# A change to a kernel

A Trainium2 kernel in raw Bass. Each change is traced through the code before it is run; then its result is given, and at the end why.

## The inputs

From the reference program:

~~~python
kernel_name = 'mk_conv_attn_hybrid_d2_conv_nchw128_1d9f73'
~~~

The reference program's inputs, by name, type and shape:

~~~text
x: float32 [4, 128, 64, 64]
L0_conv_pe: float32 [4096, 128]
L0_conv_norm_g: float32 [128]
L0_conv_norm_b: float32 [128]
L0_conv_conv1_w: float32 [128, 1, 3, 3]
L0_conv_conv1_b: float32 [128]
L0_conv_ca1_w: float32 [32, 128]
L0_conv_ca2_w: float32 [128, 32]
L0_conv_conv2_w: float32 [128, 1, 3, 3]
L0_conv_conv2_b: float32 [128]
L0_conv_head_w: float32 [1, 128]
L0_conv_head_b: float32 [1]
L0_conv_in_proj_w: float32 [512, 128]
L0_conv_conv1d_w: float32 [256, 4]
L0_conv_conv1d_b: float32 [256]
L0_conv_x_proj_w: float32 [40, 256]
L0_conv_dt_proj_w: float32 [256, 8]
L0_conv_dt_proj_b: float32 [256]
L0_conv_A_log: float32 [256, 16]
L0_conv_D: float32 [256]
L0_conv_out_proj_w: float32 [128, 256]
L1_attn_W_qkv: float32 [128, 384]
L1_attn_W_out: float32 [128, 128]
L1_attn_b_out: float32 [128]
L1_ffn_router_w: float32 [128, 8]
L1_ffn_router_b: float32 [8]
L1_ffn_expert_w: float32 [8, 128, 128]
L1_ffn_expert_b: float32 [8, 128]
~~~

## The kernel

This version passes the check below. Parts that the changes do not touch are left out, as marked.

~~~python
import numpy as np
import concourse.bass as bass
from concourse import mybir
from contextlib import ExitStack
F32, BF16, F16, I32 = mybir.dt.float32, mybir.dt.bfloat16, mybir.dt.float16, mybir.dt.int32
ALU, ACT, AX = mybir.AluOpType, mybir.ActivationFunctionType, mybir.AxisListType
B, C, H, W = 4, 128, 64, 64
L = H * W
PS = 4
NP_ = (H // PS) * (W // PS)
TT = NP_ // 128
OFF = PS * PS
NT = TT * OFF
DI, DS, DR, DC = 2 * C, 16, C // 16, 4
HD = DI // 128
CH = 512
NCH = L // CH
# ... lines 18 to 31 left out
class Kernel:
    def __init__(self, nc, ctx, ins, out, batches=B):
# ... lines 34 to 40 left out
        self.wz = sb("wz", [128, DI])
        self.wx = sb("wx", [128, DI])
        self.taps = sb("taps", [128, HD, DC])
        self.xpw = sb("xpw", [128, HD, 128])
# ... lines 45 to 89 left out
    def bank(self, n, cols=CH, at=0):
        return self.ps[:, n * CH + at:n * CH + at + cols]
# ... lines 92 to 102 left out
def setup(k):
# ... lines 104 to 115 left out
    pieces.append((k.wx[:, :], w["in_projT"][:, 0:DI]))
    pieces.append((k.wz[:, :], w["in_projT"][:, DI:2 * DI]))
# ... lines 118 to 127 left out
    for g in range(3):
        for h in range(HD):
            late.append((k.xpw[:, h, 32 * g:32 * g + 32], w["x_projT"][h * 128:(h + 1) * 128, DR:DR + 2 * DS]))
    for h in range(HD):
        late.append((k.xpw[:, h, 96:96 + DR], w["x_projT"][h * 128:(h + 1) * 128, 0:DR]))
# ... lines 133 to 137 left out
    with nc.Block() as block:
        @block.sync
        def _(sp):
            sp.sem_inc(k.sem("stored"), 32)
# ... lines 142 to 182 left out
        def _(dve):
            for t in (k.hwin[:, :], k.xpw[:, :, :], k.dtw[:, :], k.expb[:, :, :], k.small[:, :], k.routw[:, :]):
# ... lines 185 to 196 left out
def score_and_sort(k, b):
# ... lines 198 to 203 left out
    S = k.small
# ... lines 205 to 233 left out
    with nc.Block() as block:
# ... lines 235 to 244 left out
        def _(pool):
# ... lines 246 to 249 left out
            for t in range(TT):
                for y in range(PS):
                    pool.tensor_scalar(patch_tiles(xp, t, y), patch_order(x, t, y), gm, rstd, ALU.subtract, ALU.mult)\
                        .then_inc(k.sem("patches_ready"), 1)
        @block.vector
        def _(dve):
            step = Chain(dve, vch)
            for n in range(2):
                for t in range(PT):
                    dve.tensor_scalar(diag[:, n, t, :], k.ident[:, :], k.convw[:, n, t:t + 1], None, ALU.mult).then_inc(diag_s, 1)
# ... lines 260 to 263 left out
            dve.scalar_tensor_tensor(g2[:, 1:2], mv[:, 0:1], mv[:, 0:1], mv[:, 1:2], ALU.mult, ALU.add).then_inc(gn_in, 1)
            dve.wait_ge(gn_sum, 1)
            step(dve.tensor_copy(gm, k.bank(0, 1)))
            step(dve.tensor_tensor(t0, gm, gm, ALU.mult))
            step(dve.tensor_tensor(t0, k.bank(0, 1, 1), t0, ALU.subtract))
            dve.tensor_scalar(t0, t0, 1e-5, None, ALU.add).then_inc(gn_var, 1)
            dve.wait_ge(gn_std, 1)
            step(dve.reciprocal(rstd, rstd))
            step(dve.tensor_tensor(t1, rstd, rstd, ALU.mult))
            step(dve.tensor_tensor(t1, t1, t0, ALU.mult))
            step(dve.tensor_scalar(t1, t1, -0.5, 1.5, ALU.mult, ALU.add))
            step(dve.tensor_tensor(rstd, rstd, t1, ALU.mult))
            dve.wait_ge(border, 4)
            dve.tensor_scalar(inner[0], x.rearrange("p (h w) -> p h w", w=W), gm, rstd, ALU.subtract, ALU.mult).then_inc(xn, 1)
            def taps(i, g):
                dve.wait_ge(conv, NG * i + g + 1)
                for j in range(PT, 9):
                    if j > PT:
                        dve.wait_ge(taps_s, (NG * i + g) * (9 - PT) + (j - PT))
                    ins = dve.scalar_tensor_tensor(group(feat, g), tap(i, g, j), k.convw[:, i, j:j + 1],
                                                   group(k.ps, pair(i, g)) if j == PT else group(feat, g), ALU.mult, ALU.add)
# ... lines 285 to 290 left out
            step(dve.scalar_tensor_tensor(rows[1], rows[0], -1.0 / C, rows[0], ALU.mult, ALU.mult))
            dve.tensor_tensor(rows[1], k.bank(7), rows[1], ALU.add).then_inc(pv, 1)
# ... lines 293 to 295 left out
            dve.tensor_scalar(ctot, ctot, 1.0 / L, None, ALU.mult).then_inc(csm, 1)
# ... lines 297 to 302 left out
            for g in range(NT // 4):
                dve.wait_ge(tr, g + 1)
                dve.tensor_tensor(xt[:, g * CH:(g + 1) * CH], k.bank(token_bank[g]), pe_t[:, g * CH:(g + 1) * CH], ALU.add)\
# ... lines 306 to 313 left out
            dve.tensor_scalar(rs, tmv[:, :, 1], 1e-5, None, ALU.add).then_inc(xtr, 1)
            dve.wait_ge(sigs, 2)
            step(dve.tensor_scalar(rows[3], rows[3], 0.3, None, ALU.mult))
            step(dve.scalar_tensor_tensor(rows[4], rows[2], 0.7, rows[3], ALU.mult, ALU.add))
# ... lines 318 to 320 left out
            dve.scalar_tensor_tensor(bd, rows[0][:, 0:32].unsqueeze(1).broadcast_to([128, NCH, 32]), 1.0 / OFF,
                                     k.rowmask[:, :, :], ALU.mult, ALU.mult).then_inc(bd_s, 1)
            dve.wait_ge(std, 1)
            step(dve.reciprocal(rs, rs))
            for i in range(NT):
                dve.tensor_scalar(xt[:, i * 128:(i + 1) * 128], xt[:, i * 128:(i + 1) * 128], tmv[:, i, 0:1], rs[:, i:i + 1],
                                  ALU.subtract, ALU.mult).then_inc(nrm, 1)
            dve.wait_ge(bc, 1)
            step(dve.tensor_copy(smb, k.bank(3, NP_)))
            for t in range(TT):
                step(dve.scalar_tensor_tensor(junk[:, 0:128], smb[:, 128 * t:128 * t + 128], 1.0, k.ident[:, :],
                                              ALU.mult, ALU.mult, accum_out=colv[:, t:t + 1]))
                step(dve.scalar_tensor_tensor(junk, smb, colv[:, t:t + 1], k.lower[:, t, :], ALU.is_equal, ALU.mult))
                step(dve.scalar_tensor_tensor(junk, smb, colv[:, t:t + 1], junk, ALU.is_gt, ALU.add,
# ... lines 335 to 427 left out
            for o in range(0, OFF, 2):
                if o == OFF - 2:
                    pe.wait_ge(k.sem("permt_ready"), 1)
                for oo in (o, o + 1):
                    for t in range(TT):
                        last = pe.matmul(k.bank(o // 2, NP_, (oo % 2) * NP_), xt[:, (t * OFF + oo) * 128:(t * OFF + oo + 1) * 128],
                                         k.perm[:, t, :], start=t == 0, stop=t == TT - 1)
                last.then_inc(pmm, 1)
    k.clear()
XC_AT, SZ_AT, DBC_AT, XI_AT = 0, 8192, 16384, 20480
STEPS_AT = 33792
def halves(t):
    return t.rearrange("p (h n) -> p h n", h=HD)
class Steps:
    def __init__(self, k, dt_banks):
        self.k, self.dt_banks = k, dt_banks
        at = [STEPS_AT]
        def take(cols):
            at[0] += cols
            return k.at(at[0] - cols, cols)
        self.dt, self.u = [take(HD * CH) for _ in range(2)], [take(HD * CH) for _ in range(2)]
        self.ab, self.onep, self.rx = take(HD * CH), take(HD * CH), take(HD * CH)
        self.rest = self.onep[:, 0:CH]
        self.pieces = [take(CH // 2).bitcast(BF16) for _ in range(2)]
        self.end = at[0]
        self.dbc = k.at(DBC_AT, L)
        self.xc = k.at(XC_AT, HD * L).rearrange("p (h n) -> p h n", h=HD)
        (self.dt_mm, self.ab_s, self.e_s, self.w_s, self.q_s, self.ln_s, self.rx_s, self.l1_s, self.dt_s, self.hi_s, self.mid_s,
         self.r_s, self.pc_s) = (k.sem(n) for n in (
             "dt_mm", "dt_abs", "dt_exp", "dt_onep", "dt_rest", "dt_ln", "dt_relu", "log1p", "dt_ready", "high_ready",
             "middle_ready", "remainder", "pieces_ready"))
    def credit_first(self, eng):
        for s, n in ((self.dt_mm, HD), (self.ab_s, 2), (self.e_s, 1), (self.w_s, 1), (self.q_s, 1), (self.ln_s, 1), (self.rx_s, 2),
                     (self.l1_s, 1), (self.dt_s, 2), (self.hi_s, 1), (self.mid_s, 1), (self.r_s, 1), (self.pc_s, 1)):
            eng.sem_inc(s, n)
    def tensor_dt(self, pe, c, h):
        k = self.k
        pe.matmul(k.bank(self.dt_banks[h]), k.dtw[:, h * 128:(h + 1) * 128], self.dbc[:, cols_of(c)], start=True, stop=True)\
            .then_inc(self.dt_mm, 1)
    def scalar_abs(self, act, c, h):
        k = self.k
        act.wait_ge(self.dt_mm, c * HD + (h + 1))
        bank, bias = k.bank(self.dt_banks[h]), k.cols[:, C_DTB + h:C_DTB + h + 1]
        act.activation(halves(self.ab)[:, h, :], bank, ACT.Abs, bias=bias).then_inc(self.ab_s, 1)
        act.activation(halves(self.rx)[:, h, :], bank, ACT.Relu, bias=bias).then_inc(self.rx_s, 1)
    def scalar_exp(self, act, c):
        act.wait_ge(self.ab_s, c * 2 + 2)
        act.activation(self.ab, self.ab, ACT.Exp, scale=-1.0).then_inc(self.e_s, 1)
    def scalar_one_plus(self, act, c):
        act.wait_ge(self.e_s, c + 1)
        act.wait_ge(self.pc_s, c + 1)
        act.activation(self.onep, self.ab, ACT.Identity, bias=self.k.cols[:, C_ONE:C_ONE + 1]).then_inc(self.w_s, 1)
    def scalar_log(self, act, c):
        act.wait_ge(self.q_s, c + 1)
        act.activation(self.onep, self.onep, ACT.Ln).then_inc(self.ln_s, 1)
    def scalar_high(self, act, c, q):
        act.activation(self.pieces[q][0:96, :], self.dbc[0:96, cols_of(c)], ACT.Copy).then_inc(self.hi_s, 1)
    def scalar_middle(self, act, c, q):
        act.wait_ge(self.r_s, c + 1)
        act.activation(self.pieces[q][0:64, :], self.rest[0:64, :], ACT.Copy).then_inc(self.mid_s, 1)
    def vector_rounding(self, dve, c):
        dve.wait_ge(self.w_s, c + 1)
        dve.scalar_tensor_tensor(self.ab, self.onep, 1.0, self.ab, ALU.subtract, ALU.subtract).then_inc(self.q_s, 1)
    def pool_wait(self, pool, sem, value):
        pool.wait_ge(sem, value)
        pool.sem_inc(self.k.sem("pool_waits_met"), 1)
    def pool_remainder(self, pool, c, q):
        self.pool_wait(pool, self.hi_s, c + 1)
        pool.tensor_tensor(self.rest[0:64, :], self.dbc[0:64, cols_of(c)], self.pieces[q][0:64, :], ALU.subtract).then_inc(self.r_s, 1)
    def pool_low(self, pool, c, q):
        self.pool_wait(pool, self.mid_s, c + 1)
        pool.tensor_tensor(self.pieces[q][0:32, :], self.rest[0:32, :], self.pieces[q][0:32, :], ALU.subtract).then_inc(self.pc_s, 1)
    def pool_softplus(self, pool, c, q, part):
        if part == 0:
            self.pool_wait(pool, self.ln_s, c + 1)
            pool.tensor_tensor(self.onep, self.onep, self.ab, ALU.subtract).then_inc(self.l1_s, 1)
        if part == 1:
            self.pool_wait(pool, self.l1_s, c + 1)
            self.pool_wait(pool, self.rx_s, c * 2 + 2)
            pool.tensor_tensor(self.dt[q], self.onep, self.rx, ALU.add).then_inc(self.dt_s, 1)
# ... lines 508 to 515 stand in the diff
    sz = k.at(SZ_AT, HD * L).rearrange("p (h n) -> p h n", h=HD)
    dbc = k.at(DBC_AT, L)
    xi = k.at(XI_AT, HD * (DC - 1 + L)).rearrange("p (h n) -> p h n", h=HD)
    xi_mm, z_mm, xp_mm, xi_ev, z_ev, xp_ev, tap_s, xc_s = (k.sem(n) for n in (
        "xi_mm", "z_mm", "xproj_mm", "xi_ready", "z_ready", "dbc_ready", "taps_added", "xc_ready"))
    with nc.Block() as block:
        @block.tensor
# ... lines 523 to 557 stand in the diff
                    act.activation(xc[:, h, cols_of(c)], xc[:, h, cols_of(c)], ACT.Silu,
                                   bias=k.cols[:, C_CB + h:C_CB + h + 1]).then_inc(xc_s, 1)
# ... lines 560 to 601 stand in the diff
                        if t == 0:
                            dve.tensor_scalar(out, src, w, None, ALU.mult).then_inc(tap_s, 1)
                        else:
                            dve.wait_ge(tap_s, c * (HD * DC) + (HD * (t - 1) + h + 1))
# ... lines 606 to 626 stand in the diff
def scan(k):
    nc = k.nc
    B_BANK, C_BANK, DA_BANK, Y_BANK = 0, 1, 2, 6
    steps = Steps(k, (C_BANK, C_BANK))
    xc = steps.xc
    sz = k.at(SZ_AT, HD * L).rearrange("p (h n) -> p h n", h=HD)
    low = [k.at(a, HD * CH) for a in range(DBC_AT + L, STEPS_AT, HD * CH)]
    dbx, hb, g = low[0:2], low[2:6], low[6:10]
    cs = [low[10 + i // 2][:, (i % 2) * CH:(i % 2 + 1) * CH] for i in range(4)]
    assert steps.end <= ARENA
    dt, u, pieces, dt_s, rx_s, pc_s = steps.dt, steps.u, steps.pieces, steps.dt_s, steps.rx_s, steps.pc_s
    b_mm, c_mm, y_mm, da_s, dbx_s, sc_s, hl_s, hc_s, cs_s, fin_s = (k.sem(n) for n in (
        "b_mm", "c_mm", "y_mm", "da_ready", "dbx_ready", "scan_done", "hlast_saved", "hc_ready", "c_copied", "chunk_done"))
    def da(s, h):
        return k.bank(DA_BANK + HD * (s % 2) + h)
    def chunks(body, eng):
        for q in range(2):
            body(q, q, True)
        with eng.Fori(1, NCH // 2 - 1) as cc:
            for q in range(2):
                body(cc * 2 + q, q, True)
        body(NCH - 2, 0, True)
        body(NCH - 1, 1, False)
    def first(c):
        return isinstance(c, int) and c == 0
    with nc.Block() as block:
        @block.tensor
        def _(pe):
            def total(c, s):
                pe.wait_ge(hc_s, c * DS + (s + 5))
                if s == 0:
                    pe.wait_ge(fin_s, c + 1)
                    for h in range(HD):
                        pe.matmul(k.bank(Y_BANK + h), k.dmat[:, h, :], xc[:, h, cols_of(c)], start=True, stop=False)
                for h in range(HD):
                    last = pe.matmul(k.bank(Y_BANK + h), k.ident[:, :], halves(g[s % 4])[:, h, :], start=False, stop=s == DS - 1)
                last.then_inc(y_mm, 1)
            def body(c, q, more):
                pe.wait_ge(pc_s, c + 1)
                for s in range(DS):
                    n = c * DS + s
                    pe.wait_ge(dbx_s, n + 1)
                    pe.matmul(k.bank(B_BANK), k.sel[:, s, :], pieces[q], start=True, stop=True).then_inc(b_mm, 1)
                    pe.wait_ge(cs_s, n + 1)
                    if more and 1 <= s <= HD:
                        pe.wait_ge(rx_s, c * HD + (s + HD))
                    pe.matmul(k.bank(C_BANK), k.sel[:, DS + s, :], pieces[q], start=True, stop=True).then_inc(c_mm, 1)
                    if s >= 4:
                        total(c, s - 4)
                    elif not first(c):
                        total(c - 1, s - 4 + DS)
                    if more and s < HD:
                        pe.wait_ge(cs_s, n + 2)
                        steps.tensor_dt(pe, c + 1, s)
            chunks(body, pe)
            for s in range(DS - 4, DS):
                total(NCH - 1, s)
        @block.scalar
        def _(act):
            def body(c, q, more):
                act.wait_ge(dt_s, c * 2 + 1)
                for s in range(DS):
                    n = c * DS + s
                    for h in range(HD):
                        act.wait_ge(sc_s, c * (2 * DS) + (2 * s + h + 5))
                        act.activation(da(s, h), halves(dt[q])[:, h, :], ACT.Exp, scale=k.amat[:, h, s:s + 1]).then_inc(da_s, 1)
                    act.wait_ge(c_mm, n + 1)
                    act.wait_ge(hc_s, n + 1)
                    act.activation(cs[s % 4], k.bank(C_BANK), ACT.Copy).then_inc(cs_s, 1)
                    if more and s == 0:
                        steps.scalar_high(act, c + 1, 1 - q)
                    if more and s < HD:
                        steps.scalar_abs(act, c + 1, s)
                    if more and s == 2:
                        steps.scalar_exp(act, c + 1)
                    if more and s == 3:
                        steps.scalar_middle(act, c + 1, 1 - q)
                    if more and s == 7:
                        steps.scalar_one_plus(act, c + 1)
                    if more and s == 10:
                        steps.scalar_log(act, c + 1)
            chunks(body, act)
        @block.gpsimd
        def _(pool):
            def wait(sem, value):
                steps.pool_wait(pool, sem, value)
            def body(c, q, more):
                for s in range(DS):
                    wait(sc_s, c * (2 * DS) + (2 * s + 2 + 8))
                    pool.tensor_copy(k.hlast[:, s, :, :], halves(hb[s % 4])[:, :, CH - 1:CH]).then_inc(hl_s, 1)
                    wait(cs_s, c * DS + (s + 2))
                    wait(y_mm, c * DS + (s + 1))
                    pool.tensor_tensor(halves(g[s % 4]), halves(hb[s % 4]), cs[s % 4].unsqueeze(1).broadcast_to([128, HD, CH]),
                                       ALU.mult).then_inc(hc_s, 1)
                    if more and s == 0:
                        steps.pool_remainder(pool, c + 1, 1 - q)
                    if more and s == 5:
                        steps.pool_low(pool, c + 1, 1 - q)
                    if more and s in (10, 11, 12):
                        steps.pool_softplus(pool, c + 1, 1 - q, (10, 11, 12).index(s))
            pool.memset(k.hlast[:, :, :, :], 0.0).then_inc(k.sem("h_zero"), 1)
            pool.wait_ge(k.sem("h_zero"), 1)
            pool.sem_inc(hl_s, DS)
            pool.sem_inc(hc_s, 4)
            chunks(body, pool)
        @block.vector
        def _(dve):
            def inject(c, q, s):
                if s == 0:
                    dve.wait_ge(dt_s, c * 2 + 2)
                dve.wait_ge(b_mm, c * DS + (s + 1))
                dve.wait_ge(sc_s, c * (2 * DS) + (2 * s + 6))
                dve.tensor_tensor(halves(dbx[s % 2]), halves(u[q]), k.bank(B_BANK).unsqueeze(1).broadcast_to([128, HD, CH]),
                                  ALU.mult).then_inc(dbx_s, 1)
            def finish(c):
                dve.wait_ge(y_mm, c * DS + (DS + 4))
                dve.tensor_tensor(sz[:, :, cols_of(c)], k.bank(Y_BANK, 2 * CH).rearrange("p (h n) -> p h n", h=HD), sz[:, :, cols_of(c)],
                                  ALU.mult).then_inc(fin_s, 1)
            def body(c, q, more):
                inject(c, q, 0)
                for s in range(DS):
                    n = c * DS + s
                    dve.wait_ge(hl_s, n + (DS - 3))
                    dve.wait_ge(hc_s, n + 1)
                    dve.wait_ge(dbx_s, n + 2)
                    for h in range(HD):
                        dve.wait_ge(da_s, c * (2 * DS) + (2 * s + h + 1))
                        dve.tensor_tensor_scan(halves(hb[s % 4])[:, h, :], da(s, h), halves(dbx[s % 2])[:, h, :],
                                               k.hlast[:, s, h, :], ALU.mult, ALU.add).then_inc(sc_s, 1)
                        if h == 0 and s < DS - 1:
                            inject(c, q, s + 1)
                    if more and s == 8:
                        steps.vector_rounding(dve, c + 1)
                    if s == 2 and not first(c):
                        finish(c - 1)
            dve.sem_inc(dbx_s, 1)
            dve.sem_inc(cs_s, 1)
            dve.sem_inc(sc_s, 8)
            dve.sem_inc(fin_s, 1)
            dve.sem_inc(y_mm, 4)
            steps.credit_first(dve)
            chunks(body, dve)
# ... lines 769 to 771 left out
def unsort(k, b):
# ... lines 773 to 777 left out
    with nc.Block() as block:
# ... lines 779 to 810 left out
        def _(act):
            for g in range(0, NT // 4):
                act.wait_ge(o_mm, g + 1)
                act.activation(om[:, g * CH:(g + 1) * CH], k.bank(g), ACT.Copy).then_inc(o_ev, 1)
# ... lines 815 to 827 left out
def normalize(k, dve, act, tn_at, x_at, eps):
    x, tn = k.at(x_at, L), k.at(tn_at, L)
    S = k.small
# ... lines 831 to 841 left out
    dve.tensor_scalar(rs, mv[:, :, 1], eps, None, ALU.add).then_inc(var_s, 1)
# ... lines 843 to 845 left out
    for i in range(NT):
        dve.tensor_scalar(tn[:, i * 128:(i + 1) * 128], x[:, i * 128:(i + 1) * 128], mv[:, i, 0:1], rs[:, i:i + 1],
                          ALU.subtract, ALU.mult).then_inc(tn_s, 1)
# ... lines 849 to 851 left out
S_MV, S_SSQ, S_MAX, S_SC, S_U, S_PART, S_WARM = 0, 100, 102, 104, 106, 112, 149
# ... lines 853 to 859 left out
def qkv(k):
# ... lines 861 to 870 left out
    S = k.small
    ssq, mx, sc, u = (S[:, a:a + n] for a, n in ((S_SSQ, 2), (S_MAX, 2), (S_SC, 2), (S_U, 1)))
    part = S[:, S_PART:S_PART + 4 * NCH].rearrange("p (w m c) -> p w m c", w=2, m=2)
# ... lines 874 to 877 left out
    with nc.Block() as block:
# ... lines 879 to 908 left out
        def _(act):
# ... lines 910 to 913 left out
            for g in range(NG):
                act.wait_ge(tr, g + 1)
                act.activation(tnt[:, g * CH:(g + 1) * CH], k.bank(g), ACT.Copy).then_inc(tr_ev, 1)
            for m in (K_, Q_):
                for c in range(NCH):
                    act.wait_ge(mm, m * NCH + c + 1)
                    act.activation(full[m][:, c * CH:(c + 1) * CH], k.bank(c), ACT.Copy).then_inc(kept, 1)
                    act.activation(square[m][:, c * CH:(c + 1) * CH], k.bank(c), ACT.Square,
                                   accum_out=part[:, 0, m, c:c + 1]).then_inc(sq_s, 1)
# ... lines 923 to 925 left out
            for g in range(NG):
                act.wait_ge(vmm, g + 1)
                act.activation(v[:, g * CH:(g + 1) * CH], k.bank(g), ACT.Copy).then_inc(vev, 1)
            act.wait_ge(split_s, 3)
            for h in range(HEADS):
                act.wait_ge(q0_mm, h + 1)
                act.activation(qstack[:, h, 0:CH], k.bank(h), ACT.Copy).then_inc(k.sem("q0_stacked"), 1)
        @block.vector
        def _(dve):
            normalize(k, dve, None, TN_AT, T_AT, 1e-5)
            step = Chain(dve, k.sem("v_chain"))
            def split(m, a, b):
                step(dve.tensor_scalar(hi[m][:, a:b], full[m][:, a:b], sc[:, m:m + 1], None, ALU.mult))
                dve.scalar_tensor_tensor(lo[m][:, a:b], full[m][:, a:b], sc[:, m:m + 1], hi[m][:, a:b], ALU.mult, ALU.subtract)\
                    .then_inc(split_s, 1)
            for m in (K_, Q_):
                for c in range(NCH):
                    dve.wait_ge(sq_s, m * NCH + c + 1)
                    dve.reduce_max(part[:, 1, m, c:c + 1], square[m][:, c * CH:(c + 1) * CH], axis=AX.X).then_inc(k.sem("maxima"), 1)
                dve.wait_ge(k.sem("maxima"), (m + 1) * NCH)
                dve.reduce_sum(ssq[:, m:m + 1], part[:, 0, m, :], axis=AX.X).then_inc(ss_s, 1)
                step(dve.reduce_max(mx[:, m:m + 1], part[:, 1, m, :], axis=AX.X))
# ... lines 948 to 951 left out
                step(dve.scalar_tensor_tensor(x, x, s, s, ALU.mult, ALU.mult))
                step(dve.tensor_scalar(s, s, SPLIT, None, ALU.mult))
# ... lines 954 to 959 left out
            dve.tensor_tensor(u, mx[:, 0:1], mx[:, 1:2], ALU.mult).then_inc(root_s, 1)
# ... lines 961 to 970 left out
def attend(k):
# ... lines 972 to 985 left out
        before, p = (0, p + NPAIR) if p < 0 else (NA, p)
        return c * NA + (before + sum(i // 2 not in direct for i in range(p + 1)))
    def tensor(pe):
# ... lines 989 to 1007 left out
        def body(c, queries, first):
            for j in range(NJ):
                for a in range(2):
                    p = 2 * j + a
                    pe.wait_ge(exp_s, c * NPAIR + (p + (2 if p in (1, NPAIR - 1) else 1)))
                    for e in range(2):
                        h = 2 * a + e
                        for t in range(4):
                            last = pe.matmul(k.ps[32 * t:32 * t + 32, (2 * group[p] + e) * CH:(2 * group[p] + e + 1) * CH],
                                             ks[:, h, j * 128 + 32 * t:j * 128 + 32 * t + 32], queries[:, h, :],
                                             start=True, stop=True, tile_position=(0, 32 * t))
                    last.then_inc(s_mm, 1)
                    if p == 1 and not first:
                        weigh(c - 1, NJ - 1)
                    if p == 2 and not first:
                        finish(c - 1)
                if j in (3, 4):
                    weigh(c, 2 * j - 6)
                    weigh(c, 2 * j - 5)
                if j >= 5:
                    weigh(c, j - 1)
        def staged(c, i, n):
            pe.wait_ge(staged_s[i], n * 16)
            body(c, q_now[i], False)
        body(0, qs[:, :, 0:CH], True)
        with pe.Fori(0, NCH // 2 - 1) as cc:
# ... lines 1034 to 1038 left out
    def scalar(act):
        act.sem_inc(exp_s, 3)
        k.ready_table(act, ACT.Exp, 1)
        with act.Fori(0, NCH) as c:
# ... lines 1043 to 1047 left out
    def vector(dve):
        dve.sem_inc(pv_s, 4)
        dve.sem_inc(acc_s, NA)
        dve.sem_inc(norm_s, 1)
        with dve.Fori(0, NCH) as c:
            for p in range(NPAIR):
# ... lines 1054 to 1058 left out
                else:
                    dve.wait_ge(acc_s, summed(c, p) - 2)
                    dve.tensor_tensor(acc[p % 2], acc[p % 2], probs[p % 8], ALU.add).then_inc(acc_s, 1)
# ... lines 1062 to 1065 left out
            dve.tensor_tensor(ao[:, bass.ds(c * CH, CH)], k.bank(O), rl, ALU.mult).then_inc(norm_s, 1)
    return tensor, scalar, vector
def attend_guarded(k):
# ... lines 1069 to 1080 left out
    def tensor(pe):
# ... lines 1082 to 1089 left out
        with pe.Fori(0, NCH) as c:
# ... lines 1091 to 1118 left out
    def scalar(act):
        with act.Fori(0, NCH) as c:
# ... lines 1121 to 1123 left out
    def vector(dve):
        dve.sem_inc(mb_s, 1)
        dve.sem_inc(shift_s, 3)
        dve.sem_inc(pv_s, 2)
        dve.sem_inc(norm_s, 1)
        with dve.Fori(0, NCH) as c:
            for r in range(NR):
# ... lines 1131 to 1134 left out
                dve.tensor_scalar(diag, k.ident[:, :], mcol, None, ALU.mult).then_inc(diag_s, 1)
# ... lines 1136 to 1138 left out
            def add(p):
# ... lines 1140 to 1142 left out
                else:
                    dve.wait_ge(acc_s, c * NPAIR + (p - 1))
                    dve.tensor_tensor(acc[p % 2], acc[p % 2], probs[p % 4], ALU.add).then_inc(acc_s, 1)
            for p in range(NPAIR):
# ... lines 1147 to 1151 left out
                dve.tensor_tensor(probs[p % 4].rearrange("p (e n) -> p e n", e=2),
                                  k.bank(2 * (p % 3), 2 * CH).rearrange("p (e n) -> p e n", e=2),
                                  mb[:, 2 * a:2 * a + 2, :], ALU.subtract).then_inc(shift_s, 1)
                if p >= 1:
                    add(p - 1)
            add(NPAIR - 1)
# ... lines 1158 to 1161 left out
            dve.tensor_tensor(ao[:, bass.ds(c * CH, CH)], k.bank(O), rl, ALU.mult).then_inc(norm_s, 1)
            dve.wait_ge(norm_s, c + 2)
    return tensor, scalar, vector
def attention_out(k):
# ... lines 1166 to 1168 left out
    with nc.Block() as block:
        @block.tensor
        def _(pe):
            for c in range(NCH):
                pe.matmul(k.bank(c), k.wout[:, :], ao[:, cols_of(c)], start=True, stop=True).then_inc(o_mm, 1)
# ... lines 1174 to 1180 left out
        def _(act):
            for c in range(NCH):
                act.wait_ge(o_mm, c + 1)
                act.activation(ot[:, cols_of(c)], k.bank(c), ACT.Identity, bias=k.cols[:, C_BO:C_BO + 1]).then_inc(o_ev, 1)
        @block.vector
        def _(dve):
            for g in range(NT // 4):
                dve.wait_ge(t_mm, g + 1)
                dve.tensor_tensor(t1[:, g * CH:(g + 1) * CH], t1[:, g * CH:(g + 1) * CH], k.bank(g), ALU.add).then_inc(t_s, 1)
# ... lines 1190 to 1192 left out
def attention(k):
    guarded, bounded = attend_guarded(k), attend(k)
    with k.nc.Block() as block:
        @block.sync
        def _(sp):
# ... lines 1198 to 1201 left out
            for c in range(1, NCH):
                if c >= 3:
                    sp.wait_ge(k.sem("scores_mm"), (c - 1) * 2 * (L // 128))
                sp.dma_start(staged_queries(k)[c % 2], qs[:, :, cols_of(c)]).then_inc(staged_s[c % 2], 16)
# ... lines 1206 to 1233 left out
def ffn(k, b):
# ... lines 1235 to 1255 left out
        before = HE + NE * (step - 1)
# ... lines 1257 to 1259 left out
    with nc.Block() as block:
        @block.tensor
        def _(pe):
# ... lines 1263 to 1267 left out
            for a in range(2):
                pe.wait_ge(tr_ev, 4 * a + 4)
                for q in range(4):
                    last = pe.matmul(k.bank(a)[32 * q:32 * q + 32, :], k.routw[:, :], tnt[:, cols_of(4 * a + q)],
# ... lines 1272 to 1309 left out
        def _(act):
            normalize(k, None, act, TN_AT, T_AT, 1e-5)
            for g in range(NG):
                act.wait_ge(tr, g + 1)
                act.activation(tnt[:, g * CH:(g + 1) * CH], k.bank(g), ACT.Copy).then_inc(tr_ev, 1)
            for a in range(2):
                act.wait_ge(k.sem("logits_t"), a + 1)
                act.activation(lt[:, a * CH:(a + 1) * CH], k.bank(a), ACT.Copy).then_inc(k.sem("logits_kept"), 1)
# ... lines 1318 to 1320 left out
            act.activation(gt, k.bank(0, 2 * CH), ACT.Copy).then_inc(gte, 1)
            for g in range(NG):
                act.wait_ge(fm, g + 1)
                act.activation(patch_order(img, g // PS, g % PS), k.bank(FINAL_BANK + g % 2).rearrange("p (x h w) -> p x h w", x=PS, w=W // PS),
                               ACT.Copy).then_inc(fe, 1)
# ... lines 1326 to 1329 left out
        def _(dve):
# ... lines 1331 to 1338 left out
            step(dve.tensor_tensor(tmp, tmp, k.rtb[:, :].unsqueeze(1).broadcast_to([128, NT, NE]), ALU.add))
            step(dve.reduce_max(m1, tmp, axis=AX.X))
            dve.tensor_tensor(tmp, tmp, spread(m1), ALU.subtract).then_inc(lc, 1)
            dve.wait_ge(ex_s, 1)
            order = k.rank8[:, :].unsqueeze(1).broadcast_to([128, NT, NE])
            def first_max(src, top, onehot):
                step(dve.reduce_max(top, src, axis=AX.X))
                step(dve.tensor_tensor(c1, src, spread(top), ALU.is_equal))
                step(dve.tensor_tensor(c1, c1, order, ALU.mult))
# ... lines 1348 to 1350 left out
            step(dve.scalar_tensor_tensor(e2, oh1, -4.0, ex, ALU.mult, ALU.add))
            first_max(e2, m2, oh2)
            step(dve.tensor_tensor(den, m1, m2, ALU.add))
            step(dve.reciprocal(den, den))
            step(dve.tensor_tensor(gate, oh1, oh2, ALU.add))
            step(dve.tensor_tensor(gate, gate, ex, ALU.mult))
            step(dve.tensor_tensor(gate, gate, spread(den), ALU.mult))
            dve.wait_ge(gz, 1)
            dve.tensor_copy(gpad[:, :, 0:NE], gate).then_inc(gp, 1)
            def add_expert(i, hb, e):
# ... lines 1361 to 1365 left out
                dve.scalar_tensor_tensor(tile, k.bank(expert_bank(i, hb), C, e * C), gate[:, i, hb * HE + e:hb * HE + e + 1], tile,
                                         ALU.mult, ALU.add).then_inc(added, 1)
# ... lines 1368 to 1383 left out
def program(nc, ins, out):
    with ExitStack() as ctx:
        k = Kernel(nc, ctx, ins, out)
        setup(k)
        with nc.Fori(0, B) as b:
# ... lines 1389 to 1417 left out
~~~

## The check

Each version is built for the chip and then run in the instruction-level simulator with its race detector on. The run must end, and the outputs must be finite and agree with the reference within bounds. A version can fail by a data race, a semaphore race, a deadlock, NaN or inf, wrong values, a read of memory that it has not written, or a refusal by the build. The simulator fills memory that was never written with NaN and refuses most reads of bytes that still belong to an earlier tile.

## Change 1, to the kernel above

~~~diff
--- before.py
+++ after.py
@@ -508,8 +508,17 @@
         if part == 2:
             self.pool_wait(pool, self.dt_s, c * 2 + 1)
             pool.tensor_tensor(halves(self.u[q]), halves(self.dt[q]), self.xc[:, :, cols_of(c)], ALU.mult).then_inc(self.dt_s, 1)
+    def vector_softplus(self, dve, c, q):
+        dve.wait_ge(self.ln_s, c + 1)
+        dve.tensor_tensor(self.onep, self.onep, self.ab, ALU.subtract).then_inc(self.l1_s, 1)
+        dve.wait_ge(self.l1_s, c + 1)
+        dve.wait_ge(self.rx_s, c * 2 + 2)
+        dve.tensor_tensor(self.dt[q], self.onep, self.rx, ALU.add).then_inc(self.dt_s, 1)
+        dve.wait_ge(self.dt_s, c * 2 + 1)
+        dve.tensor_tensor(halves(self.u[q]), halves(self.dt[q]), self.xc[:, :, cols_of(c)], ALU.mult).then_inc(self.dt_s, 1)
 def project(k):
-    steps = Steps(k, (5, 6))
+    XI_BANK, Z_BANK, XP_BANK, DT_BANK = 0, 4, 6, 7
+    steps = Steps(k, (DT_BANK, DT_BANK))
     nc = k.nc
     x1 = k.at(X1_AT, L)
     xc = k.at(XC_AT, HD * L).rearrange("p (h n) -> p h n", h=HD)
@@ -523,35 +532,44 @@
         def _(pe):
             def xproj(c):
                 pe.wait_ge(xc_s, c * HD + HD)
-                pe.wait_ge(xp_ev, c + 1)
+                if c >= 1:
+                    pe.wait_ge(xp_ev, c)
                 for h in range(HD):
-                    last = pe.matmul(k.bank(4), k.xpw[:, h, :], xc[:, h, cols_of(c)], start=h == 0, stop=h == HD - 1)
+                    last = pe.matmul(k.bank(XP_BANK), k.xpw[:, h, :], xc[:, h, cols_of(c)], start=h == 0, stop=h == HD - 1)
                 last.then_inc(xp_mm, 1)
-            def inproj(c):
+            def inproj_x(c):
                 for h in range(HD):
-                    pe.wait_ge(xi_ev, c * HD + (h + 1))
-                    pe.matmul(k.bank(h), k.wx[:, h * 128:(h + 1) * 128], x1[:, cols_of(c)], start=True, stop=True).then_inc(xi_mm, 1)
+                    if c >= 2:
+                        pe.wait_ge(xi_ev, (c - 2) * HD + h + 1)
+                    pe.matmul(k.bank(XI_BANK + HD * (c % 2) + h), k.wx[:, h * 128:(h + 1) * 128], x1[:, cols_of(c)],
+                              start=True, stop=True).then_inc(xi_mm, 1)
+            def inproj_z(c):
                 for h in range(HD):
-                    pe.wait_ge(z_ev, c * HD + (h + 1))
-                    pe.matmul(k.bank(2 + h), k.wz[:, h * 128:(h + 1) * 128], x1[:, cols_of(c)], start=True, stop=True).then_inc(z_mm, 1)
-            inproj(0)
-            for c in range(1, 4):
-                inproj(c)
-                xproj(c - 1)
-                if c == 2:
-                    pe.wait_ge(xp_ev, 2)
+                    if c >= 1:
+                        pe.wait_ge(z_ev, (c - 1) * HD + h + 1)
+                    pe.matmul(k.bank(Z_BANK + h), k.wz[:, h * 128:(h + 1) * 128], x1[:, cols_of(c)], start=True, stop=True).then_inc(z_mm, 1)
+            inproj_x(0)
+            inproj_x(1)
+            inproj_z(0)
+            for c in range(2, NCH):
+                inproj_x(c)
+                inproj_z(c - 1)
+                xproj(c - 2)
+                if c == 3:
+                    pe.wait_ge(xp_ev, 1)
                     for h in range(HD):
+                        if h:
+                            pe.wait_ge(steps.rx_s, h)
                         steps.tensor_dt(pe, 0, h)
-            with pe.Fori(4, NCH) as c:
-                inproj(c)
-                xproj(c - 1)
+            inproj_z(NCH - 1)
+            xproj(NCH - 2)
             xproj(NCH - 1)
         @block.scalar
         def _(act):
             def keep_xi(c):
                 for h in range(HD):
                     act.wait_ge(xi_mm, c * HD + (h + 1))
-                    act.activation(xi[:, h, cols_of(c, CH, DC - 1)], k.bank(h), ACT.Copy).then_inc(xi_ev, 1)
+                    act.activation(xi[:, h, cols_of(c, CH, DC - 1)], k.bank(XI_BANK + HD * (c % 2) + h), ACT.Copy).then_inc(xi_ev, 1)
             def silu_x(c):
                 for h in range(HD):
                     act.wait_ge(tap_s, c * (HD * DC) + (HD * (DC - 1) + h + 1))
@@ -560,42 +578,47 @@
             def silu_z(c):
                 for h in range(HD):
                     act.wait_ge(z_mm, c * HD + (h + 1))
-                    act.activation(sz[:, h, cols_of(c)], k.bank(2 + h), ACT.Silu).then_inc(z_ev, 1)
+                    act.activation(sz[:, h, cols_of(c)], k.bank(Z_BANK + h), ACT.Silu).then_inc(z_ev, 1)
             def keep_dbc(c):
                 act.wait_ge(xp_mm, c + 1)
-                act.activation(dbc[:, cols_of(c)], k.bank(4), ACT.Copy).then_inc(xp_ev, 1)
-            for s, n in ((xi_ev, HD), (z_ev, HD), (xp_ev, 1)):
-                act.sem_inc(s, n)
-            def body(c):
-                keep_xi(c)
-                silu_x(c - 1)
-                silu_z(c)
-                keep_dbc(c - 1)
+                act.activation(dbc[:, cols_of(c)], k.bank(XP_BANK), ACT.Copy).then_inc(xp_ev, 1)
             keep_xi(0)
+            keep_xi(1)
             silu_z(0)
-            body(1)
-            act.wait_ge(xp_ev, 2)
+            keep_xi(2)
+            silu_x(0)
+            silu_z(1)
+            keep_xi(3)
+            keep_dbc(0)
+            silu_x(1)
+            silu_z(2)
+            keep_xi(4)
+            keep_dbc(1)
+            silu_x(2)
+            silu_z(3)
+            keep_xi(5)
+            act.wait_ge(xp_ev, 1)
             steps.scalar_high(act, 0, 0)
-            body(2)
-            steps.scalar_middle(act, 0, 0)
-            body(3)
             k.ready_table(act, ACT.Exp, 1)
             for h in range(HD):
                 steps.scalar_abs(act, 0, h)
             steps.scalar_exp(act, 0)
             steps.scalar_one_plus(act, 0)
+            steps.scalar_middle(act, 0, 0)
+            steps.scalar_log(act, 0)
             k.ready_table(act, ACT.Silu, 2)
-            with act.Fori(4, NCH - 2) as c:
-                body(c)
-            steps.scalar_log(act, 0)
-            body(NCH - 2)
-            body(NCH - 1)
-            silu_x(NCH - 1)
+            for c in range(3, NCH):
+                keep_dbc(c - 1)
+                silu_x(c)
+                if c < NCH - 1:
+                    silu_z(c + 1)
+                if c + 3 < NCH:
+                    keep_xi(c + 3)
             keep_dbc(NCH - 1)
         @block.vector
         def _(dve):
             def convolve(c):
-                dve.wait_ge(xi_ev, c * HD + (2 * HD))
+                dve.wait_ge(xi_ev, c * HD + HD)
                 for t in range(DC):
                     for h in range(HD):
                         src, w, out = xi[:, h, cols_of(c, CH, t)], k.taps[:, h, t:t + 1], xc[:, h, cols_of(c)]
@@ -606,21 +629,17 @@
                             dve.scalar_tensor_tensor(out, src, w, out, ALU.mult, ALU.add).then_inc(tap_s, 1)
             dve.memset(xi[:, :, 0:DC - 1], 0.0).then_inc(k.sem("xi_pad"), 1)
             dve.wait_ge(k.sem("xi_pad"), 1)
-            with dve.Fori(0, 5) as c:
+            for c in range(NCH):
                 convolve(c)
-            steps.vector_rounding(dve, 0)
-            with dve.Fori(5, NCH) as c:
-                convolve(c)
+                if c == 5:
+                    steps.vector_rounding(dve, 0)
+            steps.vector_softplus(dve, 0, 0)
         @block.gpsimd
         def _(pool):
             for p in steps.pieces:
                 pool.memset(p[96:128, :], 0.0).then_inc(k.sem("p_zero"), 1)
             steps.pool_remainder(pool, 0, 0)
             steps.pool_low(pool, 0, 0)
-            for part in range(3):
-                if part == 2:
-                    steps.pool_wait(pool, xc_s, HD)
-                steps.pool_softplus(pool, 0, 0, part)
     k.clear()
 def cols_of(c, n=CH, at=0):
     return slice(c * n + at, (c + 1) * n + at) if isinstance(c, int) else bass.ds(c * n + at, n)
~~~

### Trace

1. The diff, in order.
 - `Steps.vector_softplus`: a new DVE helper over `onep`, `ab`, `rx`, `dt[q]`, `u[q]`, `xc`; semaphores `ln_s`, `l1_s`, `rx_s`, `dt_s`.
 - `project`: banks named XI 0 to 3, Z 4 and 5, XP 6, DT 7 for both halves.
 - PE: `xproj`, `inproj_x` and `inproj_z` use uncredited waits. The loop is unrolled with xi two chunks ahead. `tensor_dt` sits at `c == 3`, with a new `rx_s` wait for h = 1.
 - ACT: credits removed, a new hand-written order, and `scalar_middle` moved behind `scalar_one_plus`.
 - DVE: `convolve` waits `c * HD + HD`; `vector_rounding` after chunk 5; `vector_softplus` last.
 - Pool: the three softplus parts removed.

2. Banks. `XI_BANK + HD * (c % 2) + h` gives 0,1 for even c and 2,3 for odd c. Z takes 4,5, XP takes 6 and DT takes 7. All eight banks are distinct by role, and every output is 512 fp32 columns, one bank. No overlap between roles.

3. xi bank reuse. `inproj_x(2)` writes bank 0 after `xi_ev >= 1`, which is `keep_xi(0)` h=0. For c=7, h=1 the wait is `xi_ev >= 12`, and keep_xi(5) h=1 is the 12th increment. ACT alone increments it, in queue order, so the count names the reader of that bank. Ordered.

4. z and xp reuse. `inproj_z(1)` waits `z_ev >= 1`, the reader of bank 4 in chunk 0; at c=7, h=1 it waits 14, which is silu_z(6) h=1. `xproj(1)` waits `xp_ev >= 1`, the `keep_dbc(0)` evacuation; `xproj(7)` waits 7. The removed credits (HD, HD, 1) match the values lowered by the same amounts. These close.

5. DVE `convolve`. With the credit of 2 gone, `xi_ev >= c * HD + HD` is 2 at c=0, both halves of chunk 0. Chunk 0 is stored at columns 3 to 514, and tap t reads t to t+511, at most 514; columns 0 to 2 are the pad, ordered by `xi_pad`. At c=7 the wait is 16. That closes too.

6. Legality of the helper: its operands are SBUF arena tiles on DVE, the same operations Pool ran. Waits on `ln_s`, `l1_s`, `rx_s` and `dt_s` for c=0 are 1, 1, 2 and 1. Its `u` product reads chunk 0 of xc. DVE has no explicit `xc_s` wait there, but `ln_s` follows `silu_x(0)` on ACT, and ACT's chain through `xp_mm` (the x projection waited `xc_s >= 2`) covers it. No race is visible here.

7. PE order by hand: x0, x1, z0; then c=2: x2, z1, xproj0; c=3: x3, z2, xproj1, then dt h=0, `pe.wait_ge(steps.rx_s, h)` with h=1, dt h=1; then c=4: x4, z3, xproj2. By the dt point xi_mm has received 4 chunks times 2 = 8 increments.

8. ACT order by hand: keep_xi(0), keep_xi(1), silu_z(0), keep_xi(2), silu_x(0), silu_z(1), keep_xi(3), keep_dbc(0), silu_x(1), silu_z(2), keep_xi(4), keep_dbc(1), silu_x(2), silu_z(3), keep_xi(5), then `scalar_high`, the Exp table, `scalar_abs(0, 0)`.

9. Does the early part progress? keep_xi(3) needs xi_mm 8, given by x3. keep_dbc(0) needs xproj0, which waits xc_s 2 from silu_x(0), earlier on ACT. z2 waits z_ev up to 4 from silu_z(1). silu_x(1) waits taps of chunk 1, which DVE makes after xi_ev 4. silu_z(2) needs z2, issued before xproj1. xproj1 needs xc_s 4 and xp_ev 1, both present. So PE reaches `tensor_dt(pe, 0, 0)` and ACT reaches keep_xi(4).

10. Who gives `rx_s >= 1`? Only `scalar_abs` increments it: `act.activation(halves(self.rx)[:, h, :], ...).then_inc(self.rx_s, 1)`. In `project` no `credit_first` is called; that call stands in `scan`. The semaphore reset inside `k.clear()` is among omitted lines, but on the first batch nothing printed raises `rx_s` before this phase.

11. Can ACT reach `scalar_abs(0, 0)`? Before it stands keep_xi(4), whose first wait is `xi_mm >= 4*2 + 1 = 9`. The ninth increment is the matmul of `inproj_x(4)` h=0, issued in the c=4 trip. PE stands at the `rx_s` wait in the c=3 trip with xi_mm = 8. PE waits for ACT and ACT waits for PE. The wait holds PE's own instruction stream; the Trainium skill's TensorE page lets only LDWEIGHTS be pulled ahead and keeps MATMULs in program order, so x4 cannot slip past.

12. Could another engine break the cycle? DVE convolve(4) waits xi_ev 10, which needs keep_xi(4); DVE stops after chunk 3. Pool waits `hi_s >= 1`, which comes from `scalar_high` behind keep_xi(5). Nobody else raises xi_mm or rx_s.

13. The remaining place: the ACT tail. `scalar_one_plus(act, 0)` has `act.wait_ge(self.pc_s, c + 1)`, so pc_s >= 1. That comes from `pool_low`, which waits `mid_s >= 1`, given only by `scalar_middle(act, 0, 0)`. The new order places that call after `scalar_one_plus`. Before the change `scalar_middle` came first. With no credit on `pc_s` in this phase, this is a second cycle, ACT against Pool, even if the first were absent.

14. Weighing. Bank reuse, tap windows and the DVE helper hold up as far as they run. Two circular waits are certain on any schedule; the PE/ACT one over `rx_s` and `xi_mm` is met first, and no unordered access was found in the work ahead of it. The forecast is that the first batch stalls in `project`.

Verdict before the run: it deadlocks (chance of passing: 2 in 100).

### Result

The version deadlocked.

~~~text
DeadlockException: Deadlock detected!
simulate(): machine quiescent with 49 timeline(s) still parked — deadlock:
  core 0 I-1021: parked on SemWait { wait: SyncWait { sync_type: semaphore, id: 156, ant_name: Some("xi_mm"), wait_mode: sem_ge_imm, wait_value: Some(9), wait_reg: None }, receive_overhead_ns: 8 }
  core 0 I-1179: parked on SemWait { wait: SyncWait { sync_type: semaphore, id: 159, ant_name: Some("xi_ready"), wait_mode: sem_ge_imm, wait_value: Some(10), wait_reg: None }, receive_overhead_ns: 7 }
[cut]
~~~

## Trying a fix

Steps 10 to 12 found it: the parked `xi_mm` 9 is `keep_xi(4)`, the parked `xi_ready` 10 is `convolve(4)`; the PE line is cut. Step 13's `pc_s` cycle lies behind. `tensor_dt` belongs between `inproj_x(5)` and `xproj(3)`, whose `silu_x(3)` follows `scalar_abs`; `scalar_middle` before `scalar_one_plus`.

~~~diff
--- before.py
+++ after.py
@@ -555,6 +555,5 @@
                 inproj_x(c)
                 inproj_z(c - 1)
-                xproj(c - 2)
-                if c == 3:
+                if c == 5:
                     pe.wait_ge(xp_ev, 1)
                     for h in range(HD):
@@ -562,4 +561,5 @@
                             pe.wait_ge(steps.rx_s, h)
                         steps.tensor_dt(pe, 0, h)
+                xproj(c - 2)
             inproj_z(NCH - 1)
             xproj(NCH - 2)
@@ -604,6 +604,6 @@
                 steps.scalar_abs(act, 0, h)
             steps.scalar_exp(act, 0)
+            steps.scalar_middle(act, 0, 0)
             steps.scalar_one_plus(act, 0)
-            steps.scalar_middle(act, 0, 0)
             steps.scalar_log(act, 0)
             k.ready_table(act, ACT.Silu, 2)
~~~

Before its `rx_s` wait PE has now issued everything through x5 and z4, so ACT reaches `scalar_abs`. Middle then releases `pool_low`, `pc_s` releases `scalar_one_plus`, and DVE's rounding after chunk 5 releases the log. The tail pairs each xproj with an earlier silu and evacuation. The remaining risk is a race in the never-reached DVE softplus or in the left-out `ready_table`; the waits `ln_s`, `rx_s` and `dt_s` appear to cover its operands. Chance of passing: 88 in 100.

The patched version passed the check.

The run confirms that `project` no longer stalls and that the waits behind it close; the patched version was not run on a chip. The patch cures both cycles and keeps the new banks, unrolled loop and DVE softplus. It gives up issuing dt in the `c == 3` trip; h = 0, which has no `rx_s` wait, could have stayed there. The move of `scalar_middle` was not tested alone.

## Why change 1 failed

The deciding rule comes from the code: an increment must not stand behind a wait that depends on it. Before the change the two dt halves had banks 5 and 6 and no `rx_s` wait between them, and `scalar_middle` stood ahead of `scalar_one_plus`. The Trainium skill's page "Debugging Trainium Hangs" lists unsatisfiable waits as a cause of hangs, so a chip would hang too (not run).

The trace in hindsight. Steps 7, 10 and 11 decided it. Step 12 foresaw the parked `xi_ev` wait.

Step 4 is false where it says the removed credits "(HD, HD, 1) match the values lowered by the same amounts". The tensor wait on `xi_ev` went from `c * HD + (h + 1)` to `(c - 2) * HD + h + 1`, down 4, against a credit of 2; the extra 2 comes from the second pair of xi banks.

Step 10 left `k.clear()` open; the parked waits fit its reading of the first batch. The second cycle in step 13 is real by the code, was not reached in the run, and is absent from the patched version.

To carry over. When queues are reordered by hand or a wait is added to one, list each queue's order and check for every wait that the increment it needs does not stand behind work which that same wait holds back. After one cycle is found, check the other moved calls as well, here `scalar_middle` against the `pc_s` wait.
